# A change to a kernel

A Trainium2 kernel in raw Bass. Each change is traced through the code before it is run; then its result is given, and at the end why.

## The inputs

From the reference program:

~~~python
kernel_name = 'mk_seq_preln_d1_jaxref_r4_a7e169'
~~~

The reference program's inputs, by name, type and shape:

~~~text
L0_attn_x: float32 [4, 512, 512]
L0_attn_w_qkv: float32 [512, 1536]
L0_attn_w_out: float32 [512, 512]
L0_attn_ln_scale: float32 [32]
L0_attn_ln_bias: float32 [32]
L0_ffn_gate_weight: float32 [16, 512]
L0_ffn_expert_bias: float32 [16]
L0_ffn_gate_proj: float32 [16, 256, 512]
L0_ffn_up_proj: float32 [16, 256, 512]
L0_ffn_down_proj: float32 [16, 512, 256]
L0_ffn_shared_gate: float32 [256, 512]
L0_ffn_shared_up: float32 [256, 512]
L0_ffn_shared_down: float32 [512, 256]
~~~

## The kernel

This version passes the check below. Parts that the changes do not touch are left out, as marked.

~~~python
from contextlib import ExitStack
import numpy as np
import concourse.bass as bass
from concourse import mybir
F32 = mybir.dt.float32
F16 = mybir.dt.float16
I32 = mybir.dt.int32
ALU = mybir.AluOpType
ACT = mybir.ActivationFunctionType
AX_X = mybir.AxisListType.X
P = 128
B, N, E = 4, 512, 512
H, D = 16, 32
HG = P // D
NG = H // HG
T = B * N
MB = N // P
EC = E // P
NX, TOPK, NGR, GTOP = 16, 4, 4, 2
GSZ = NX // NGR
FF = 256
FC = FF // P
ROUTE_SCALE = 2.5
# ... lines 24 to 30 stand in the diff
NEG = 1.0e30
class Tile:
    def __init__(self, r, lo):
        self.r, self.lo, self.par = r, lo, lo % 2
    def at(self, d=0):
        return self.lo + d if self.r is None else self.r * 2 + (self.lo + d)
    def plus(self, d):
        return Tile(self.r, self.lo + d)
    def uses(self, d=0):
        return self.lo // 2 + 1 + d if self.r is None else self.r + (self.lo // 2 + 1 + d)
    def is_(self, n):
# ... lines 42 to 47 stand in the diff
        step(Tile(r, lo + 1))
def constants():
    c = {}
    inv = (1.0 / np.float32(10000.0) ** (np.arange(0, D, 2, dtype=np.float32) / np.float32(D))).astype(np.float32)
    t = np.arange(N, dtype=np.float32)[:, None] * inv[None, :]
    cos, sin = np.cos(t).astype(np.float32), np.sin(t).astype(np.float32)
    lay = lambda a: a.reshape(MB, P, D).transpose(1, 0, 2)
# ... lines 55 to 60 stand in the diff
    e = np.arange(NX)
    c["tie16"] = np.tile((e[None, :] < e[:, None]).reshape(1, NX * NX), (P, 1))
    g = np.arange(NGR)
    c["tie4"] = np.tile((g[None, :] < g[:, None]).reshape(1, NGR * NGR), (P, 1))
    c["iota"] = np.tile(np.arange(NCOL)[None, :], (P, 1))
    col = np.arange(NCOL).reshape(CH, P).T
    c["col_piece"] = col % JB
    c["col_onehot"] = (col // JB)[:, :, None] == e[None, None, :]
# ... lines 69 to 93 stand in the diff
        qT = over([NG, N])
        kT = over([NG, N])
# ... lines 96 to 101 stand in the diff
        gwT = sb("gwT", [P, EC, NX])
        ebias = sb("ebias", [P, NX])
        onehot = sb("onehot", [P, TB, TOPK, NX])
        cw = sb("cw", [P, TB, TOPK])
# ... lines 106 to 113 stand in the diff
        tile_hot = sb("tile_hot", [P, CH, RT])
        d16, d16i, d2 = sb("d16", [P, 2, NX]), sb("d16i", [P, 2, NX], I32), sb("d2", [P, 3, CH])
        sl = sb("sl", [P, TB, TOPK])
        att = ExitStack()
        sa = lambda n, s, d=F32: att.enter_context(nc.sbuf_tensor(n, s, d))
        xin = sa("xin", [P, MB, E])
        xres = sa("xres", [P, MB, E])
        vtok = sa("vtok", [P, MB, E])
# ... lines 122 to 124 left out
        s_p4 = sa("s_p4", [P, 2, HG, N])
        st = sa("st", [P, MB, 6])
        mv = sa("mv", [P, MB, 2])
# ... lines 128 to 133 stand in the diff
        sc, bi, mb, rank, ws = (sa(n, [P, MB, NX]) for n in ("sc", "bi", "mb", "rank", "ws"))
        sel = sa("sel", [P, MB, NX])
        gp = sa("gp", [P, 8, MB * NGR * 2])
# ... lines 137 to 142 left out
        ra = s_p4[:].rearrange("p a b n -> p (a b n)")[:, 0:MB * TOPK * P // 2].bitcast(F16).rearrange(
            "p (i r) -> p i r", i=MB * TOPK)
        rb = s_p4[:].rearrange("p a b n -> p (a b n)")[:, 1024:1024 + MB * TOPK * NCOL // 2].bitcast(F16).rearrange(
            "p (i c) -> p i c", i=MB * TOPK)
# ... lines 147 to 168 stand in the diff
        xT_ps, xT_sb, qkv_ps = sem("xT_ps"), sem("xT_sb"), sem("qkv_ps")
        rope_parts, rotated, mean_ready, centred, squares, hvar, hstd, hrstd, qkn_ready = map(sem, (
            "rope_parts", "rotated", "mean_ready", "centred", "squares", "hvar", "hstd", "hrstd", "qkn_ready"))
        v_sb, qkT_ps, qkT_sb = sem("v_sb"), sem("qkT_ps"), sem("qkT_sb")
        scores_ps, sq_done, p4_done, p4_masked, pv_done, att_done = map(sem, (
            "scores_ps", "sq_done", "p4_done", "p4_masked", "pv_done", "att_done"))
        proj_ps, x1_ready, var2, std2, xn2_ready = map(sem, ("proj_ps", "x1_ready", "var2", "std2", "xn2_ready"))
        x2T_ps, x2T_sb, logits_ps, scores_sig, sel_ready, pos_ps, ab_ready, tab_ps = map(sem, (
# ... lines 177 to 203 stand in the diff
            for k, v in cst.items():
                sp.dma_start(C[k][:], v).then_inc(consts_in, 16)
            for j in range(HG):
                if j < 2:
                    sp.dma_start(ln_s[64 * j:64 * j + 64, :], ln_scale[64 * j:64 * j + 64, :]).then_inc(consts_in, 16)
                else:
                    sp.dma_start(ln_b[64 * j - 128:64 * j - 64, :], ln_bias[64 * j - 128:64 * j - 64, :]).then_inc(consts_in, 16)
            sp.dma_start(gwT[:], gate_w).then_inc(consts_in, 16)
            sp.dma_start(ebias[:], expert_bias).then_inc(consts_in, 16)
# ... lines 213 to 279 stand in the diff
        def _(pe):
            pe.wait_ge(consts_in, 16 * NCST)
            pe.wait_ge(memset_done, 1)
            with pe.Fori(0, B) as b:
                for m in range(MB):
# ... lines 285 to 287 left out
                    for c in range(EC):
                        mm = pe.transpose(quad(bank[4 + m % 2])[:, c], xin[:, m, c * P:c * P + P], ident)
                    mm.then_inc(xT_ps, 1)
                pe.wait_ge(wqkv_in, 16)
                def qk_transposes(m):
# ... lines 293 to 295 left out
                    for w in range(2):
                        for g in range(NG):
                            mm = pe.transpose(quad(bank[6 + w])[:, g], qkn[:, w * E + g * P:w * E + g * P + P], ident)
                        mm.then_inc(qkT_ps, 1)
                for m in range(MB):
                    pe.wait_ge(xT_sb, b * MB + (m + 1))
                    for w in range(3):
                        if m:
                            pe.wait_ge(*((rope_parts, b * MB + m) if w < 2 else (v_sb, b * MB + m)))
                        for c in range(EC):
                            mm = pe.matmul(bank[w][:], xnT[:, c, m * P:m * P + P], wqkv[:, c, w * E:w * E + E],
                                           start=(c == 0), stop=(c == EC - 1))
                        mm.then_inc(qkv_ps, 1)
# ... lines 309 to 313 left out
                for i in range(NG * MB + 1):
                    if i < NG * MB:
                        g, kb = divmod(i, MB)
                        for j in range(HG):
                            if i:
                                pe.wait_ge(sq_done, b * (NG * MB * HG) + (HG * (i - 1) + j + 1))
# ... lines 320 to 322 left out
                    if i:
                        g, kb = divmod(i - 1, MB)
                        if kb == 0 and g:
                            pe.wait_ge(att_done, b * NG + g)
                        for j in range(HG):
                            pe.wait_ge(p4_masked, b * (NG * MB * HG) + (HG * (i - 1) + j + 1))
# ... lines 329 to 332 left out
                            mm = pe.matmul(bank[7][r, P * kb:N], ones[:, 0:D], p4,
                                           start=(kb == 0), stop=(kb == MB - 1), skip_group_check=True)
                        mm.then_inc(pv_done, 1)
                pe.wait_ge(wout_in, 16)
                pe.wait_ge(att_done, b * NG + NG)
                for m in range(MB):
                    for g in range(NG):
                        mm = pe.matmul(bank[m][:], attT[:, g, m * P:m * P + P], wout[:, g, :],
                                       start=(g == 0), stop=(g == NG - 1))
                    mm.then_inc(proj_ps, 1)
                def logits(m):
                    pe.wait_ge(x2T_sb, b * MB + (m + 1))
                    for c in range(EC):
                        mm = pe.matmul(bank[6][:, m * NX:m * NX + NX], x2T[:, m % 2, c, :], gwT[:, c, :],
                                       start=(c == 0), stop=(c == EC - 1))
                    return mm
                for m in range(MB):
                    pe.wait_ge(xn2_ready, b * MB + (m + 1))
                    if m >= 2:
                        pe.wait_ge(x2T_sb, b * MB + (m - 1))
                    for c in range(EC):
                        mm = pe.transpose(quad(bank[4 + m % 2])[:, c], xn2[:, m, c * P:c * P + P], ident)
                    mm.then_inc(x2T_ps, 1)
# ... lines 356 to 359 left out
                for m in range(MB):
                    o = bank[7][:, m * NX:m * NX + NX]
                    pe.matmul(o, C["before"][:], sel[:, m, :], start=True, stop=False)
                    mm = pe.matmul(o, ones[:], seen[:, m, :], start=False, stop=True)
                mm.then_inc(pos_ps, 1)
                pe.wait_ge(ab_ready, b + 1)
                for h in range(CH):
                    for i in range(MB * TOPK):
                        mm = pe.matmul(bank[6][:, h * P:h * P + P], rb[:, i, h * P:h * P + P], ra[:, i, :],
                                       start=(i == 0), stop=(i == MB * TOPK - 1))
                mm.then_inc(tab_ps, 1)
            pe.wait_ge(sel_ready, B + 1)
            pe.matmul(bank[7][:, 0:NX], ones[:], seen[:, 0, :], start=True, stop=True).then_inc(count_ps, 1)
            def gather_T(t):
                k = t.par
# ... lines 375 to 420 stand in the diff
            for h in range(CH):
# ... lines 422 to 440 stand in the diff
                for m in range(MB):
                    act.wait_ge(xT_ps, b * MB + (m + 1))
                    act.activation(xnT[:, :, m * P:m * P + P], quad(bank[4 + m % 2]), ACT.Copy).then_inc(xT_sb, 1)
                def qkT(m):
                    for w, dst in enumerate((qT, kT)):
                        act.wait_ge(qkT_ps, b * (2 * MB) + (2 * m + w + 1))
                        act.activation(dst[:, :, m * P:m * P + P], quad(bank[6 + w]), ACT.Identity,
                                       bias=ln_b[:, 0:1], scale=ln_s[:, 0:1]).then_inc(qkT_sb, 1)
                for m in range(MB):
                    act.wait_ge(qkv_ps, b * (3 * MB) + (3 * m + 3))
                    act.activation(vtok[:, m, :], bank[2][:], ACT.Copy).then_inc(v_sb, 1)
# ... lines 452 to 454 left out
                    act.activation(hs[:, 1, :], hs[:, 0, :], ACT.Sqrt, bias=eps[:, 0:1], scale=1.0 / D).then_inc(hstd, 1)
# ... lines 456 to 458 left out
                for i in range(NG * MB):
                    kb = i % MB
                    for j in range(HG):
                        n = HG * i + j
                        act.wait_ge(scores_ps, b * (NG * MB * HG) + (n + 1))
# ... lines 464 to 471 stand in the diff
                act.wait_ge(logits_ps, b + 1)
                act.activation(sc[:].rearrange("p m e -> p (m e)"), bank[6][:, 0:MB * NX], ACT.Sigmoid).then_inc(scores_sig, 1)
            def copy_T(t):
                k = t.par
# ... lines 476 to 504 stand in the diff
                for m in range(MB):
                    pool.wait_ge(rope_parts, b * MB + (m + 1))
                    pool.tensor_tensor(t1[:], t1[:], t2[:], ALU.add).then_inc(rotated, 1)
                    pool.wait_ge(mean_ready, b * MB + (m + 1))
                    pool.tensor_tensor(heads(t1[:]), heads(t1[:]), per_head(hs[:, 0, :]), ALU.subtract).then_inc(centred, 1)
# ... lines 510 to 512 left out
                    pool.tensor_tensor(heads(qkn[:]), heads(t1[:]), per_head(hs[:, 2, :]), ALU.mult).then_inc(qkn_ready, 1)
                for n in range(NG * MB * HG):
                    pool.wait_ge(p4_done, b * (NG * MB * HG) + (n + 1))
                    d = s_p4[:, (n // HG) % 2, n % HG, 0:P]
                    pool.tensor_tensor(d, d, C["causal"][:], ALU.mult).then_inc(p4_masked, 1)
            def step(t):
                k = t.par
                if not t.below(2):
# ... lines 521 to 551 stand in the diff
            dve.wait_ge(memset_done, 1)
            heads = lambda a: a.rearrange("p (h d) -> p h d", d=D)
# ... lines 554 to 560 left out
            def normed(dst, src, ready):
                dve.reciprocal(sd[:], sd[:])
                dve.drain()
# ... lines 564 to 569 stand in the diff
                    norm_stats(m, xin, var1 if m == MB - 1 else None)
                dve.wait_ge(std1, b + 1)
                normed(xin, xin, xn_ready)
                for m in range(MB):
# ... lines 574 to 577 left out
                    for w in range(2):
                        ps, a1, a2 = heads(bank[w][:]), heads(t1[:, w * E:w * E + E]), heads(t2[:, w * E:w * E + E])
                        dve.tensor_tensor(a1, ps, cos, ALU.mult)
                        for h in range(2):
                            lo, hi = h * D // 2, (1 - h) * D // 2
# ... lines 583 to 588 left out
                    dve.tensor_scalar(hs[:, 0, :], hs[:, 0, :], 1.0 / D, None, ALU.mult).then_inc(mean_ready, 1)
                    dve.wait_ge(squares, b * MB + (m + 1))
                    dve.tensor_reduce(hs[:, 0, :], heads(t2[:]), AX_X, ALU.add).then_inc(hvar, 1)
                    dve.wait_ge(hstd, b * MB + (m + 1))
                    dve.reciprocal(hs[:, 2, :], hs[:, 1, :]).then_inc(hrstd, 1)
                def finish(g):
                    dve.wait_ge(pv_done, b * (NG * MB) + (g * MB + MB))
                    dve.reciprocal(rec, bank[7][:])
                    dve.drain()
                    dve.tensor_tensor(attT[:, g, :], bank[6][:], rec, ALU.mult).then_inc(att_done, 1)
                for i in range(NG * MB):
                    kb = i % MB
                    if i >= 2:
                        dve.wait_ge(pv_done, b * (NG * MB) + (i - 1))
                    for j in range(HG):
# ... lines 604 to 609 stand in the diff
                dve.wait_ge(xres_in, b * 16 + 16)
                for m in range(MB):
                    dve.wait_ge(proj_ps, b * MB + (m + 1))
                    dve.tensor_tensor(xres[:, m, :], xres[:, m, :], bank[m][:], ALU.add).then_inc(x1_ready, 1)
                dve.drain()
                for m in range(MB):
# ... lines 616 to 621 stand in the diff
                dve.tensor_tensor(bi[:], sc[:], ebias[:].unsqueeze(1).to_broadcast([P, MB, NX]), ALU.add)
                dve.drain()
# ... lines 624 to 628 left out
                mx = gp[:, 0, 0:n2].rearrange("p (g two) -> p g two", two=2)
# ... lines 630 to 666 left out
                ranks(rank[:], mb[:], NX, C["tie16"][:])
                dve.tensor_scalar(sel[:], rank[:], float(TOPK), None, ALU.is_lt)
# ... lines 669 to 675 stand in the diff
                dve.drain()
                dve.tensor_scalar(tmp4[:, 0:MB], tmp4[:, 0:MB], 1e-20, None, ALU.add)
# ... lines 678 to 726 left out
            nt, base = d16[:, 0, :], d16[:, 1, :]
# ... lines 728 to 753 left out
            dve.tensor_scalar(d2[:, 0, :], d2[:, 0, :], -1.0, None, ALU.add)
            dve.drain()
# ... lines 756 to 812 stand in the diff
    a = {k.replace("L0_", ""): np.asarray(v) for k, v in inputs.items()}
    put = np.ascontiguousarray
# ... lines 815 to 821 stand in the diff
        "w_out": put(a["attn_w_out"].reshape(EC, P, E).transpose(1, 0, 2)),
        "ln_scale": put(np.tile(a["attn_ln_scale"], HG)[:, None]),
# ... lines 824 to 831 stand in the diff
    dram = lambda n, v: nc.dram_tensor(n, v.shape, F32, kind="ExternalInput").ap()
    aps = {k: dram(k, v) for k, v in arrays.items()}
    cst = {k: dram("const_" + k, v) for k, v in consts.items()}
    out = nc.dram_tensor("out", (B, N, E), F32, kind="ExternalOutput").ap()
    build(nc, cst=cst, out=out, **aps)
# ... lines 837 to 839 left out
~~~

## The check

Each version is built for the chip and then run in the instruction-level simulator with its race detector on. The run must end, and the outputs must be finite and agree with the reference within bounds. A version can fail by a data race, a semaphore race, a deadlock, NaN or inf, wrong values, a read of memory that it has not written, or a refusal by the build. The simulator fills memory that was never written with NaN and refuses most reads of bytes that still belong to an earlier tile.

## Change 1, to the kernel above

~~~diff
--- before.py
+++ after.py
@@ -24,7 +24,12 @@
 EPS = 1e-5
 TB = T // P
 RT = T * TOPK // P + NX
-NT = TB + RT
+NT = RT + TB
+XS, WS = 1024.0, 256.0
+HMAX = 4096.0
+NC6 = EC + FC
+HC = NC6 // 2
+PIECE = HC * E // 2
 JB = T // P
 NCOL = NX * JB
 CH = NCOL // P
@@ -42,6 +47,8 @@
         return self.r is None and self.lo == n
     def below(self, n):
         return self.r is None and self.lo < n
+    def shared(self):
+        return self.lo >= RT
 def tile_pairs(eng, lo, hi, step):
     with eng.Fori(0, (hi - lo) // 2) as r:
         step(Tile(r, lo))
@@ -55,6 +62,7 @@
     c["rope_cos"] = lay(np.concatenate([cos, cos], 1))
     c["rope_sin"] = lay(np.concatenate([-sin, sin], 1))
     c["ident"] = np.eye(P)
+    c["ident16"] = np.eye(P)
     i = np.arange(P)
     c["causal"] = i[:, None] <= i[None, :]
     c["before"] = i[:, None] < i[None, :]
@@ -69,25 +77,30 @@
     c["col_id"] = np.repeat((col // JB + 1)[:, :, None], P, 2)
     c["token"] = np.arange(T).reshape(TB, P).T
     return {k: np.ascontiguousarray(v.reshape(P, -1).astype(np.float32)) for k, v in c.items()}
-def build(nc, x, w_qkv, w_out, ln_scale, ln_bias, gate_w, expert_bias, w_gu, w_dn, cst, out):
+def build(nc, x, w_qkv, w_out, ln_scale, ln_bias, gate_w, expert_bias, w_experts, cst, out):
     ctx = ExitStack()
     with ctx:
         sb = lambda n, s, d=F32: ctx.enter_context(nc.sbuf_tensor(n, s, d))
         sem = lambda n: ctx.enter_context(nc.semaphore(n))
         x1_dram = nc.dram_tensor("x1_scratch", [TB, P, E], F32, kind="Internal").ap()
-        xn_dram = nc.dram_tensor("xn_scratch", [T, E], F32, kind="Internal").ap()
-        y_dram = nc.dram_tensor("y_scratch", [NT * P, E], F32, kind="Internal").ap()
+        xn_dram = nc.dram_tensor("xn_scratch", [T, 2 * E], F16, kind="Internal").ap()
+        w16_dram = nc.dram_tensor("w16_scratch", [(NX + 1) * P, 2, NC6, E], F16, kind="Internal").ap()
+        y_dram = nc.dram_tensor("y_scratch", [RT * P, E], F32, kind="Internal").ap()
         EW = EC * 2 * FF
         arena = sb("arena", [P, (NX + 1) * EW])
-        EARLY = 9
-        top = [EARLY * EW]
+        EARLY = 6
+        SPLIT = 3
+        stage = arena[:, EARLY * EW:EARLY * EW + 2 * HC * E].rearrange("p (j n) -> p j n", j=2)
+        halves = arena[:, EARLY * EW + 2 * HC * E:EARLY * EW + 4 * HC * E].bitcast(F16).rearrange(
+            "p (j h n) -> p j h n", j=2, h=2)
+        top = [(EARLY + SPLIT) * EW]
         def over(shape):
             n = int(np.prod(shape))
             a = arena[:, top[0]:top[0] + n]
             top[0] += n
             assert top[0] <= (NX + 1) * EW
             return a.rearrange("p (a b) -> p a b", a=shape[0]) if len(shape) == 2 else a
-        gu = arena[:].rearrange("p (e c n) -> p e c n", e=NX + 1, c=EC)
+        gu = arena[:].bitcast(F16).rearrange("p (e h c n) -> p e h c n", e=NX + 1, h=2, c=EC)
         wqkv = over([EC, 3 * E])
         wout = over([EC, E])
         xnT = over([EC, N])
@@ -96,6 +109,7 @@
         s_sq = over([HG, N])
         C = {k: sb("c_" + k, [P, v.shape[1]]) for k, v in cst.items()}
         ident = C["ident"][:]
+        ident16 = sb("ident16", [P, P], F16)
         ln_s, ln_b = sb("ln_s", [P, 1]), sb("ln_b", [P, 1])
         eps = sb("eps", [P, 1])
         ones = sb("ones", [P, P])
@@ -106,8 +120,8 @@
         pos = sb("pos", [P, TB, TOPK])
         slot_tab = sb("slot_tab", [P, CH, P])
         seen = sb("seen", [P, MB + 1, NX])
-        row_id = sb("row_id", [P, NT], I32)
-        expert_id = sb("expert_id", [P, NT], I32)
+        row_id = sb("row_id", [P, RT], I32)
+        expert_id = sb("expert_id", [P, RT], I32)
         slot_id = sb("slot_id", [P, TB, TOPK], I32)
         oh4 = sb("oh4", [P, MB * TOPK * NX])
         tmp4 = sb("tmp4", [P, MB])
@@ -128,6 +142,7 @@
         sd = sa("sd", [P, MB])
         hs = sa("hs", [P, 3, 2 * H])
         rec = t2[:, 0:N]
+        xn16 = vtok[:].rearrange("p m e -> p (m e)").bitcast(F16).rearrange("p (m h e) -> p m h e", m=MB, h=2)
         xn2 = xin
         attT = xnT
         x2T = t1[:].rearrange("p (k c n) -> p k c n", k=2, c=EC)
@@ -147,22 +162,28 @@
         att.close()
         moe = ExitStack()
         sm = lambda n, s, d=F32: moe.enter_context(nc.sbuf_tensor(n, s, d))
-        xg = sm("xg", [P, 2, E])
+        xg = sm("xg", [P, 2, 2 * EC, P], F16)
         gidx = sm("gidx", [P, 2], I32)
-        xgT = sm("xgT", [P, 2, EC, P])
-        wd = sm("wd", [P, 2, FC, E])
+        xgT = sm("xgT", [P, 2, 2 * EC, P], F16)
+        wd = sm("wd", [P, 2, 2, FC, E], F16)
         sg = sm("sg", [P, 2, FF])
         hh = sm("hh", [P, 2, FF])
-        hT = sm("hT", [P, 2, FC, P])
+        h16 = sm("h16", [P, 2, 2, FF], F16)
+        hsc = sm("hsc", [P, 2, 4])
+        hT = sm("hT", [P, 2, 2 * FC, P], F16)
         yy = sm("yy", [P, 2, E])
-        fin = sm("fin", [P, 2, 2, E])
+        x1r = sm("x1r", [P, 2, E])
         gath = sm("gath", [P, 2, TOPK, E])
         cidx = sm("cidx", [P, 2, TOPK], I32)
-        ccw = sm("ccw", [P, 2, TOPK])
         moe.close()
         bank = [ctx.enter_context(nc.psum_tensor(f"bank{i}", [P, 512], F32)) for i in range(8)]
         quad = lambda bk: bk[:].rearrange("p (c n) -> p c n", c=4)
-        consts_in, wqkv_in, wout_in, early_in, late_in = map(sem, ("consts_in", "wqkv_in", "wout_in", "early_in", "late_in"))
+        oct16 = lambda bk: bk[:].bitcast(F16).rearrange("p (c n) -> p c n", c=8)
+        consts_in, wqkv_in, wout_in, experts_in = map(sem, ("consts_in", "wqkv_in", "wout_in", "experts_in"))
+        stage_in = [sem("stage_in0"), sem("stage_in1")]
+        halves_out = [sem("halves_out0"), sem("halves_out1")]
+        hi_done, lo_done, xhi_done, xn16_ready, hsc_ready = map(sem, (
+            "hi_done", "lo_done", "xhi_done", "xn16_ready", "hsc_ready"))
         xin_in, xres_in, x1_out, xn2_out = map(sem, ("xin_in", "xres_in", "x1_out", "xn2_out"))
         memset_done = sem("memset_done")
         var1, std1, xn_ready = sem("var1"), sem("std1"), sem("xn_ready")
@@ -177,27 +198,29 @@
             "x2T_ps", "x2T_sb", "logits_ps", "scores_sig", "sel_ready", "pos_ps", "ab_ready", "tab_ps"))
         count_ps, tiles_known, ids_ps, ids_ready, slots_ready = map(sem, (
             "count_ps", "tiles_known", "ids_ps", "ids_ready", "slots_ready"))
-        shared_ids, chain = sem("shared_ids"), sem("chain")
+        chain = sem("chain")
         xg_in = [sem("xg_in0"), sem("xg_in1")]
         wd_in = [sem("wd_in0"), sem("wd_in1")]
         y_out = [sem("y_out0"), sem("y_out1")]
         gT_ps, gT_sb, gu_ps, silu_done, h_ready, hT_ps, hT_sb, y_ps, y_sb = map(sem, (
             "gT_ps", "gT_sb", "gu_ps", "silu_done", "h_ready", "hT_ps", "hT_sb", "y_ps", "y_sb"))
-        fin_in = [sem("fin_in0"), sem("fin_in1")]
+        x1r_in = [sem("x1r_in0"), sem("x1r_in1")]
         gath_in = [sem("gath_in0"), sem("gath_in1")]
         fin_out = [sem("fin_out0"), sem("fin_out1")]
-        ccw_ready, fin_ready = sem("ccw_ready"), sem("fin_ready")
+        fin_ready = sem("fin_ready")
         NCST = len(cst) + 6
         block = ctx.enter_context(nc.Block())
-        def over_tiles(eng, step, first_routed=lambda: None):
+        def over_tiles(step):
             for t in range(3):
                 step(Tile(None, t))
-            tile_pairs(eng, 3, TB - 1, step)
-            step(Tile(None, TB - 1))
-            first_routed()
-            step(Tile(None, TB))
-            tile_pairs(eng, TB + 1, NT - 1, step)
+            yield 3, RT - 1
+            step(Tile(None, RT - 1))
+            step(Tile(None, RT))
+            yield RT + 1, NT - 1
             step(Tile(None, NT - 1))
+        def all_tiles(eng, step):
+            for lo, hi in over_tiles(step):
+                tile_pairs(eng, lo, hi, step)
         @block.sync
         def _(sp):
             sp.dma_start(xin[:], x[0]).then_inc(xin_in, 16)
@@ -213,67 +236,88 @@
             sp.dma_start(wqkv, w_qkv).then_inc(wqkv_in, 16)
             sp.dma_start(xres[:], x[0]).then_inc(xres_in, 16)
             sp.dma_start(wout, w_out).then_inc(wout_in, 16)
-            for e in range(EARLY):
-                sp.dma_start(gu[:, e], w_gu[e]).then_inc(early_in, 16)
+            def load_half(n):
+                if n >= 2:
+                    sp.wait_ge(lo_done, 2 * (n - 1))
+                e, j = divmod(n, 2)
+                sp.dma_start(stage[:, j], w_experts[e][:, j]).then_inc(stage_in[j], 16)
+            def store_half(n):
+                sp.wait_ge(lo_done, 2 * (n + 1))
+                e, j = divmod(n, 2)
+                sp.dma_start(w16_dram[e * P:e * P + P, :, HC * j:HC * j + HC, :].rearrange("p h c n -> p h (c n)"),
+                             halves[:, j]).then_inc(halves_out[j], 16)
+            def load_experts(lo, hi):
+                for j in range(2):
+                    sp.wait_ge(halves_out[j], 16 * hi)
+                for e in range(lo, hi):
+                    sp.dma_start(gu[:, e].rearrange("p h c n -> p h (c n)"),
+                                 w16_dram[e * P:e * P + P, :, 0:EC, :].rearrange("p h c n -> p h (c n)")
+                                 ).then_inc(experts_in, 16)
+            NH = 2 * (NX + 1)
+            load_half(0)
+            load_half(1)
+            for n in range(2):
+                store_half(n)
+                load_half(n + 2)
             for b in range(B):
+                for n in range(2 + 8 * b, 10 + 8 * b):
+                    store_half(n)
+                    if n + 2 < NH:
+                        load_half(n + 2)
+                if b == 1:
+                    load_experts(0, EARLY)
                 sp.wait_ge(x1_ready, MB * (b + 1))
                 sp.dma_start(x1_dram[MB * b:MB * b + MB].rearrange("m p e -> p m e"), xres[:]).then_inc(x1_out, 16)
-                sp.wait_ge(xn2_ready, MB * (b + 1))
-                sp.dma_start(xn_dram[N * b:N * b + N].rearrange("(m p) e -> p m e", p=P), xn2[:]).then_inc(xn2_out, 16)
+                sp.wait_ge(xn16_ready, b + 1)
+                sp.dma_start(xn_dram[N * b:N * b + N].rearrange("(m p) e -> p m e", p=P),
+                             xn16.rearrange("p m h e -> p m (h e)")).then_inc(xn2_out, 16)
                 if b + 1 < B:
-                    sp.wait_ge(xn2_out, 16 * (b + 1))
                     sp.wait_ge(x2T_ps, MB * (b + 1))
                     sp.dma_start(xin[:], x[b + 1]).then_inc(xin_in, 16)
                     sp.wait_ge(x1_out, 16 * (b + 1))
                     sp.dma_start(xres[:], x[b + 1]).then_inc(xres_in, 16)
             sp.wait_ge(proj_ps, MB * B)
             sp.wait_ge(tab_ps, B)
-            for e in range(EARLY, NX + 1):
-                sp.dma_start(gu[:, e], w_gu[e]).then_inc(late_in, 16)
+            load_experts(EARLY, NX + 1)
             sp.wait_ge(x1_out, 16 * B)
             sp.wait_ge(xn2_out, 16 * B)
-            sp.wait_ge(shared_ids, 1)
-            def store(t):
-                k = t.par
-                sp.wait_ge(y_sb, t.at(1))
-                sp.dma_start(y_dram[bass.ds(t.at() * P, P), :], yy[:, k]).then_inc(y_out[k], 16)
             def load(t):
                 k = t.par
                 if not t.below(2):
                     sp.wait_ge(y_ps, t.at(-1))
-                e = sp.value_load(expert_id[0:1, bass.ds(t.at(), 1)], min_val=0, max_val=NX)
-                sp.dma_start(wd[:, k].rearrange("p c n -> p (c n)"), w_dn[bass.ds(e * P, P), :]).then_inc(wd_in[k], 16)
+                e = 0
+                if not t.shared():
+                    e = sp.value_load(expert_id[0:1, bass.ds(t.at(), 1)], min_val=0, max_val=NX)
+                sp.dma_start(wd[:, k].rearrange("p h c n -> p h (c n)"),
+                             w16_dram[bass.ds(e * P, P), :, EC:NC6, :].rearrange("p h c n -> p h (c n)")
+                             ).then_inc(wd_in[k], 16)
+                if t.shared():
+                    sp.wait_ge(gT_ps, t.at(-1))
+                    sp.dma_start(xg[:, k].rearrange("p c n -> p (c n)"),
+                                 xn_dram[bass.ds(t.plus(-RT).at() * P, P), :]).then_inc(xg_in[k], 16)
+                    if not (t.is_(RT) or t.is_(RT + 1)):
+                        sp.wait_ge(fin_ready, t.at(-RT - 1))
+                    sp.dma_start(x1r[:, k], x1_dram[bass.ds(t.plus(-RT).at(), 1)].rearrange("m p e -> p (m e)")
+                                 ).then_inc(x1r_in[k], 16)
+            def store(t):
+                k = t.par
+                if t.shared():
+                    sp.wait_ge(fin_ready, t.at(1 - RT))
+                    sp.dma_start(o[bass.ds(t.plus(-RT).at(), 1)].rearrange("m p e -> p (m e)"), yy[:, k]
+                                 ).then_inc(fin_out[k], 16)
+                else:
+                    sp.wait_ge(y_sb, t.at(1))
+                    sp.dma_start(y_dram[bass.ds(t.at() * P, P), :], yy[:, k]).then_inc(y_out[k], 16)
+            def step(t):
+                if not t.is_(NT - 1):
+                    load(t.plus(1))
+                if not t.is_(0):
+                    store(t.plus(-1))
+            o = out.rearrange("b (m p) e -> (b m) p e", p=P)
+            sp.wait_ge(ids_ready, 1)
             load(Tile(None, 0))
-            def step(t):
-                k = t.par
-                if t.is_(NT - 1):
-                    store(t)
-                    return
-                load(t.plus(1))
-                store(t)
-            step(Tile(None, 0))
-            tile_pairs(sp, 1, TB - 1, step)
-            sp.wait_ge(ids_ready, 1)
-            tile_pairs(sp, TB - 1, NT - 1, step)
-            step(Tile(None, NT - 1))
-            for k in range(2):
-                sp.wait_ge(y_out[k], 16 * NT // 2)
-            o = out.rearrange("b (m p) e -> (b m) p e", p=P)
-            def comb_in(m, k):
-                sp.dma_start(fin[:, k, 0], x1_dram[bass.ds(m, 1)].rearrange("m p e -> p (m e)")).then_inc(fin_in[k], 16)
-                sp.dma_start(fin[:, k, 1], y_dram[bass.ds(m * P, P), :]).then_inc(fin_in[k], 16)
-            def comb_out(m, k):
-                sp.wait_ge(fin_ready, m + 1)
-                sp.dma_start(o[bass.ds(m, 1)].rearrange("m p e -> p (m e)"), fin[:, k, 0]).then_inc(fin_out[k], 16)
-            comb_in(0, 0)
-            comb_in(1, 1)
-            with sp.Fori(0, TB // 2 - 1) as r:
-                for k in range(2):
-                    comb_out(2 * r + k, k)
-                    sp.wait_ge(fin_out[k], 16 * r + 16)
-                    comb_in(2 * r + k + 2, k)
-            for k in range(2):
-                comb_out(TB - 2 + k, k)
+            all_tiles(sp, step)
+            store(Tile(None, NT - 1))
             for k in range(2):
                 sp.wait_ge(fin_out[k], 16 * TB // 2)
         @block.tensor
@@ -375,46 +419,49 @@
                 pe.wait_ge(xg_in[k], t.uses() * 16)
                 if not t.below(2):
                     pe.wait_ge(gT_sb, t.at(-1))
-                for c in range(EC):
-                    mm = pe.transpose(quad(bank[k])[:, c], xg[:, k, c * P:c * P + P], ident)
+                for c in range(2 * EC):
+                    mm = pe.transpose(oct16(bank[k])[:, c], xg[:, k, c], ident16[:])
                 mm.then_inc(gT_ps, 1)
-            def gate_up(t, e):
-                k = t.par
-                pe.wait_ge(gT_sb, t.at(1))
-                if not t.below(2):
-                    pe.wait_ge(h_ready, t.at(-1))
-                for c in range(EC):
-                    w = gu[:, 0, c, :] if e is None else gu[:, bass.ds(e, 1), c, :]
-                    mm = pe.matmul(bank[2 + k][:], xgT[:, k, c, :], w, start=(c == 0), stop=(c == EC - 1))
-                mm.then_inc(gu_ps, 1)
-            def down(t):
+            def gate_up(t, e, chunks):
+                k = t.par
+                for c in chunks:
+                    for xh, wh in ((0, 0), (0, 1), (1, 0)):
+                        w = gu[:, 0, wh, c, :] if e is None else gu[:, bass.ds(e, 1), wh, c, :]
+                        mm = pe.matmul(bank[2 + k][:], xgT[:, k, xh * EC + c, :], w,
+                                       start=(c == 0 and xh + wh == 0), stop=(c == EC - 1 and xh == 1))
+                return mm
+            def hidden_T(t):
                 k = t.par
                 pe.wait_ge(h_ready, t.at(1))
                 if not t.below(1):
                     pe.wait_ge(hT_sb, t.at())
-                for c in range(FC):
-                    mm = pe.transpose(bank[4][:, c * P:c * P + P], hh[:, k, c * P:c * P + P], ident)
+                for c in range(2 * FC):
+                    mm = pe.transpose(oct16(bank[4])[:, c], h16[:, k, c // FC, (c % FC) * P:(c % FC) * P + P], ident16[:])
                 mm.then_inc(hT_ps, 1)
+            def down(t):
+                k = t.par
                 pe.wait_ge(hT_sb, t.at(1))
                 pe.wait_ge(wd_in[k], t.uses() * 16)
                 if not t.below(2):
                     pe.wait_ge(y_sb, t.at(-1))
                 for c in range(FC):
-                    mm = pe.matmul(bank[5 + k][:], hT[:, k, c, :], wd[:, k, c, :], start=(c == 0), stop=(c == FC - 1))
+                    for hh_, wh in ((0, 0), (0, 1), (1, 0)):
+                        mm = pe.matmul(bank[5 + k][:], hT[:, k, hh_ * FC + c, :], wd[:, k, wh, c, :],
+                                       start=(c == 0 and hh_ + wh == 0), stop=(c == FC - 1 and hh_ == 1))
                 mm.then_inc(y_ps, 1)
-            def step(t, routed):
-                k = t.par
-                e = pe.value_load(expert_id[0:1, bass.ds(t.at(), 1)], min_val=0, max_val=NX) if routed else None
+            def step(t):
+                e = None if t.shared() else pe.value_load(expert_id[0:1, bass.ds(t.at(), 1)], min_val=0, max_val=NX)
                 if not t.is_(NT - 1):
                     gather_T(t.plus(1))
-                gate_up(t, e)
+                pe.wait_ge(gT_sb, t.at(1))
+                if not t.below(2):
+                    pe.wait_ge(h_ready, t.at(-1))
+                gate_up(t, e, range(EC // 2))
+                if not t.is_(0):
+                    hidden_T(t.plus(-1))
+                gate_up(t, e, range(EC // 2, EC)).then_inc(gu_ps, 1)
                 if not t.is_(0):
                     down(t.plus(-1))
-            pe.wait_ge(early_in, 16 * EARLY)
-            gather_T(Tile(None, 0))
-            for t in range(3):
-                step(Tile(None, t), False)
-            tile_pairs(pe, 3, TB - 3, lambda t: step(t, False))
             pe.wait_ge(tiles_known, 1)
             for h in range(CH):
                 pe.matmul(bank[7][:, 0:RT], slot_tab[:, h, :], tile_hot[:, h, :], start=(h == 0), stop=(h == CH - 1))
@@ -422,19 +469,23 @@
                 mm = pe.matmul(bank[7][:, RT:2 * RT], C["col_id"][:, h * P:h * P + P], tile_hot[:, h, :],
                                start=(h == 0), stop=(h == CH - 1))
             mm.then_inc(ids_ps, 1)
-            step(Tile(None, TB - 3), False)
-            step(Tile(None, TB - 2), False)
-            step(Tile(None, TB - 1), False)
-            pe.wait_ge(late_in, 16 * (NX + 1 - EARLY))
             pe.wait_ge(ids_ready, 1)
-            tile_pairs(pe, TB, NT - 2, lambda t: step(t, True))
-            step(Tile(None, NT - 2), True)
-            step(Tile(None, NT - 1), True)
+            pe.wait_ge(experts_in, 16 * (NX + 1))
+            gather_T(Tile(None, 0))
+            all_tiles(pe, step)
+            hidden_T(Tile(None, NT - 1))
             down(Tile(None, NT - 1))
         @block.scalar
         def _(act):
             act.wait_ge(consts_in, 16 * NCST)
             act.wait_ge(memset_done, 1)
+            def split_hi(j, q):
+                a = slice(q * PIECE, q * PIECE + PIECE)
+                act.activation(halves[:, j, 0, a], stage[:, j, a], ACT.Copy, scale=WS).then_inc(hi_done, 1)
+            for j in range(2):
+                act.wait_ge(stage_in[j], 16)
+                for q in range(2):
+                    split_hi(j, q)
             with act.Fori(0, B) as b:
                 act.wait_ge(var1, b + 1)
                 act.activation(sd[:], mv[:, :, 1], ACT.Sqrt, bias=eps[:, 0:1]).then_inc(std1, 1)
@@ -464,8 +515,16 @@
                         if i:
                             act.wait_ge(p4_done, b * (NG * MB * HG) + (n - HG + 1))
                         act.activation(s_sq[:, j, 0:N - P * kb], bank[j][:, 0:N - P * kb], ACT.Square).then_inc(sq_done, 1)
+                    j, q = i // 2 % 2, i % 2
+                    if q == 0:
+                        act.wait_ge(stage_in[j], b * (16 * MB) + 16 * (i // 4 + 2))
+                        act.wait_ge(halves_out[j], b * (16 * MB) + 16 * (i // 4 + 1))
+                    split_hi(j, q)
                 act.wait_ge(var2, b + 1)
                 act.activation(sd[:], mv[:, :, 1], ACT.Sqrt, bias=eps[:, 0:1]).then_inc(std2, 1)
+                for m in range(MB):
+                    act.wait_ge(xn2_ready, b * MB + (m + 1))
+                    act.activation(xn16[:, m, 0, :], xn2[:, m, :], ACT.Copy, scale=XS).then_inc(xhi_done, 1)
                 for m in range(MB):
                     act.wait_ge(x2T_ps, b * MB + (m + 1))
                     act.activation(x2T[:, m % 2], quad(bank[4 + m % 2]), ACT.Copy).then_inc(x2T_sb, 1)
@@ -476,29 +535,27 @@
                 act.wait_ge(gT_ps, t.at(1))
                 if not t.below(2):
                     act.wait_ge(gu_ps, t.at(-1))
-                act.activation(xgT[:, k], quad(bank[k]), ACT.Copy).then_inc(gT_sb, 1)
+                act.activation(xgT[:, k], oct16(bank[k]), ACT.Copy).then_inc(gT_sb, 1)
             def step(t):
                 k = t.par
                 if not t.is_(NT - 1):
                     copy_T(t.plus(1))
                 act.wait_ge(gu_ps, t.at(1))
                 if not t.below(2):
-                    act.wait_ge(h_ready, t.at(-1))
-                act.activation(sg[:, k], bank[2 + k][:, 0:FF], ACT.Silu).then_inc(silu_done, 1)
+                    act.wait_ge(hsc_ready, t.at(-1))
+                act.activation(sg[:, k], bank[2 + k][:, 0:FF], ACT.Silu, scale=1.0 / (XS * WS)).then_inc(silu_done, 1)
             act.wait_ge(ab_ready, B)
             copy_T(Tile(None, 0))
-            over_tiles(act, step)
+            all_tiles(act, step)
         @block.gpsimd
         def _(pool):
             pool.memset(ones[:], 1.0)
             pool.memset(seen[:, 0, :], 0.0)
             pool.memset(slot_tab[:], 0.0)
             pool.memset(eps[:], EPS)
-            pool.memset(expert_id[:, 0:TB], 0)
             pool.drain()
             pool.memset(tile_hot[:], 0.0).then_inc(memset_done, 1)
             pool.wait_ge(consts_in, 16 * NCST)
-            pool.tensor_copy(row_id[:, 0:TB], C["token"][:]).then_inc(shared_ids, 1)
             heads = lambda a: a.rearrange("p (h d) -> p h d", d=D)
             per_head = lambda a: a.unsqueeze(2).to_broadcast([P, 2 * H, D])
             with pool.Fori(0, B) as b:
@@ -521,31 +578,33 @@
                     pool.wait_ge(gT_ps, t.at(-1))
                 pool.tensor_copy(gidx[:, k:k + 1], row_id[:, bass.ds(t.at(), 1)])
                 pool.drain()
-                pool.indirect_dma_start(out=xg[:, k], out_offset=None, in_=xn_dram,
+                pool.indirect_dma_start(out=xg[:, k].rearrange("p c n -> p (c n)"), out_offset=None, in_=xn_dram,
                                         in_offset=bass.IndirectOffsetOnAxis(ap=gidx[:, k:k + 1], axis=0)
                                         ).then_inc(xg_in[k], 16)
             pool.wait_ge(ab_ready, B)
             pool.wait_ge(xn2_out, 16 * B)
             pool.wait_ge(x1_out, 16 * B)
             pool.wait_ge(tab_ps, B)
-            over_tiles(pool, step, lambda: pool.wait_ge(ids_ready, 1))
-            pool.wait_ge(slots_ready, 1)
-            for k in range(2):
-                pool.wait_ge(y_out[k], 16 * NT // 2)
-            def comb(m, k):
-                pool.tensor_copy(cidx[:, k], slot_id[:, bass.ds(m, 1), :].rearrange("p a k -> p (a k)"))
-                pool.tensor_copy(ccw[:, k], cw[:, bass.ds(m, 1), :].rearrange("p a k -> p (a k)")).then_inc(ccw_ready, 1)
+            pool.wait_ge(ids_ready, 1)
+            for t in range(4):
+                step(Tile(None, t))
+            tile_pairs(pool, 4, RT, step)
+            def gather_slots(t):
+                k = t.par
+                if not (t.is_(0) or t.is_(1)):
+                    pool.wait_ge(fin_ready, t.at(-1))
+                pool.tensor_copy(cidx[:, k], slot_id[:, bass.ds(t.at(), 1), :].rearrange("p a k -> p (a k)"))
                 pool.drain()
                 for c in range(TOPK):
                     pool.indirect_dma_start(out=gath[:, k, c], out_offset=None, in_=y_dram,
                                             in_offset=bass.IndirectOffsetOnAxis(ap=cidx[:, k, c:c + 1], axis=0)
                                             ).then_inc(gath_in[k], 16)
-            comb(0, 0)
-            comb(1, 1)
-            with pool.Fori(1, TB // 2) as r:
-                for k in range(2):
-                    pool.wait_ge(fin_ready, r * 2 + (k - 1))
-                    comb(2 * r + k, k)
+            pool.wait_ge(slots_ready, 1)
+            for k in range(2):
+                pool.wait_ge(y_out[k], 16 * RT // 2)
+            for t in range(2):
+                gather_slots(Tile(None, t))
+            tile_pairs(pool, 2, TB, gather_slots)
         @block.vector
         def _(dve):
             dve.wait_ge(consts_in, 16 * NCST)
@@ -564,6 +623,14 @@
                 for m in range(MB):
                     dve.tensor_scalar(dst[:, m, :], src[:, m, :], mv[:, m, 0:1], sd[:, m:m + 1],
                                       ALU.subtract, ALU.mult).then_inc(ready, 1)
+            def split_lo(j, q):
+                a = slice(q * PIECE, q * PIECE + PIECE)
+                dve.scalar_tensor_tensor(out=halves[:, j, 1, a], in0=stage[:, j, a], scalar=WS, in1=halves[:, j, 0, a],
+                                         op0=ALU.mult, op1=ALU.subtract).then_inc(lo_done, 1)
+            dve.tensor_copy(ident16[:], C["ident16"][:]).then_inc(chain, 1)
+            for n in range(4):
+                dve.wait_ge(hi_done, n + 1)
+                split_lo(n // 2, n % 2)
             with dve.Fori(0, B) as b:
                 dve.wait_ge(xin_in, b * 16 + 16)
                 for m in range(MB):
@@ -604,6 +671,8 @@
                         dve.wait_ge(sq_done, b * (NG * MB * HG) + (HG * i + j + 1))
                         s2 = s_sq[:, j, 0:N - P * kb]
                         dve.tensor_tensor(s_p4[:, i % 2, j, 0:N - P * kb], s2, s2, ALU.mult).then_inc(p4_done, 1)
+                    dve.wait_ge(hi_done, b * (NG * MB) + (4 + i + 1))
+                    split_lo(i // 2 % 2, i % 2)
                     if i and kb == 0:
                         finish(i // MB - 1)
                 finish(NG - 1)
@@ -616,6 +685,11 @@
                     norm_stats(m, xres, var2 if m == MB - 1 else None)
                 dve.wait_ge(std2, b + 1)
                 normed(xn2, xres, xn2_ready)
+                for m in range(MB):
+                    dve.wait_ge(xhi_done, b * MB + (m + 1))
+                    i = dve.scalar_tensor_tensor(out=xn16[:, m, 1, :], in0=xn2[:, m, :], scalar=XS, in1=xn16[:, m, 0, :],
+                                                 op0=ALU.mult, op1=ALU.subtract)
+                i.then_inc(xn16_ready, 1)
                 fl = lambda a: a.rearrange("p m e -> p (m e)")
                 dve.tensor_copy(tok4[:], C["token"][:, bass.ds(b * MB, MB)])
                 dve.wait_ge(scores_sig, b + 1)
@@ -669,7 +743,7 @@
                 dve.drain()
                 for m in range(MB):
                     dve.tensor_tensor(seen[:, m + 1, :], seen[:, m, :], sel[:, m, :], ALU.add).then_inc(chain, 1)
-                    dve.wait_ge(chain, b * MB + (m + 1))
+                    dve.wait_ge(chain, b * MB + (m + 2))
                 dve.tensor_tensor(ws[:], sc[:], sel[:], ALU.mult).then_inc(sel_ready, 1)
                 dve.drain()
                 dve.tensor_reduce(tmp4[:, 0:MB], ws[:], AX_X, ALU.add)
@@ -756,57 +830,72 @@
             for h in range(CH):
                 k = dve.tensor_scalar(tile_hot[:, h, :], C["iota"][:, 0:RT], d2[:, 0, h:h + 1], None, ALU.is_equal)
             k.then_inc(tiles_known, 1)
-            def ids():
-                dve.wait_ge(ids_ps, 1)
-                dve.tensor_copy(row_id[:, TB:NT], bank[7][:, 0:RT])
-                dve.tensor_copy(expert_id[:, TB:NT], bank[7][:, RT:2 * RT]).then_inc(ids_ready, 1)
-                for m in range(TB):
-                    o = oh4[:, 0:TOPK * NX].rearrange("p (k e) -> p k e", k=TOPK)
-                    dve.tensor_tensor(o, onehot[:, m], base.unsqueeze(1).to_broadcast([P, TOPK, NX]), ALU.mult)
-                    dve.drain()
-                    dve.tensor_reduce(sl[:, m, :], o, AX_X, ALU.add)
-                    dve.drain()
-                dve.tensor_scalar(sl[:], sl[:], float(P), float(T), ALU.mult, ALU.add)
-                dve.drain()
-                dve.tensor_tensor(sl[:], sl[:], pos[:], ALU.add)
-                dve.drain()
-                dve.tensor_copy(slot_id[:], sl[:]).then_inc(slots_ready, 1)
-            def finish_h(t):
-                k = t.par
-                dve.wait_ge(hT_ps, t.at(1))
-                dve.tensor_copy(hT[:, k].rearrange("p c n -> p (c n)"), bank[4][:, 0:FF]).then_inc(hT_sb, 1)
-                dve.wait_ge(y_ps, t.at(1))
-                if not t.below(2):
-                    dve.wait_ge(y_out[k], t.uses(-1) * 16)
-                dve.tensor_copy(yy[:, k], bank[5 + k][:]).then_inc(y_sb, 1)
-            def step(t):
-                k = t.par
+            dve.wait_ge(ids_ps, 1)
+            dve.tensor_copy(row_id[:], bank[7][:, 0:RT])
+            dve.tensor_copy(expert_id[:], bank[7][:, RT:2 * RT]).then_inc(ids_ready, 1)
+            for m in range(0, TB, MB):
+                o = oh4[:].rearrange("p (m k e) -> p m k e", m=MB, k=TOPK)
+                dve.tensor_tensor(o, onehot[:, m:m + MB], base.unsqueeze(1).unsqueeze(1).to_broadcast(
+                    [P, MB, TOPK, NX]), ALU.mult)
+                dve.drain()
+                dve.tensor_reduce(sl[:, m:m + MB, :], o, AX_X, ALU.add)
+                dve.drain()
+            dve.scalar_tensor_tensor(out=sl[:], in0=sl[:], scalar=float(P), in1=pos[:], op0=ALU.mult, op1=ALU.add)
+            dve.drain()
+            dve.tensor_copy(slot_id[:], sl[:]).then_inc(slots_ready, 1)
+            def hidden(t):
+                k = t.par
+                h, mx = hh[:, k], hsc[:, k, 0:1]
                 dve.wait_ge(silu_done, t.at(1))
+                dve.tensor_tensor(h, sg[:, k], bank[2 + k][:, FF:2 * FF], ALU.mult).then_inc(hsc_ready, 1)
+                dve.drain()
+                dve.tensor_reduce(mx, h, AX_X, ALU.max, apply_absolute_value=True)
+                dve.drain()
+                dve.tensor_scalar(hsc[:, k, 1:2], mx, 1e-30, 1.0 / HMAX, ALU.max, ALU.mult)
+                dve.drain()
+                dve.reciprocal(hsc[:, k, 2:3], hsc[:, k, 1:2])
+                dve.tensor_scalar(hsc[:, k, 3:4], hsc[:, k, 1:2], 1.0 / (XS * WS * WS), None, ALU.mult)
                 if not t.below(2):
                     dve.wait_ge(hT_ps, t.at(-1))
-                dve.tensor_tensor(hh[:, k], sg[:, k], bank[2 + k][:, FF:2 * FF], ALU.mult).then_inc(h_ready, 1)
-                if not t.is_(0):
-                    finish_h(t.plus(-1))
-            for t in range(3):
-                step(Tile(None, t))
-            tile_pairs(dve, 3, TB - 3, step)
-            ids()
-            tile_pairs(dve, TB - 3, NT - 1, step)
-            step(Tile(None, NT - 1))
-            finish_h(Tile(None, NT - 1))
-            with dve.Fori(0, TB // 2) as r:
-                for k in range(2):
-                    dve.wait_ge(fin_in[k], r * 32 + 32)
-                    dve.tensor_tensor(fin[:, k, 0], fin[:, k, 0], fin[:, k, 1], ALU.add)
+                dve.tensor_scalar(h, h, hsc[:, k, 2:3], None, ALU.mult)
+                dve.drain()
+                dve.tensor_copy(h16[:, k, 0], h)
+                dve.drain()
+                dve.tensor_tensor(h16[:, k, 1], h, h16[:, k, 0], ALU.subtract).then_inc(h_ready, 1)
+            def output(t):
+                k = t.par
+                dve.wait_ge(hT_ps, t.at(1))
+                dve.tensor_copy(hT[:, k], oct16(bank[4])[:, 0:2 * FC]).then_inc(hT_sb, 1)
+                if t.shared():
+                    s = t.plus(-RT)
+                    dve.wait_ge(x1r_in[k], s.uses() * 16)
+                    if s.is_(0) or s.is_(1):
+                        dve.wait_ge(y_out[k], 16 * RT // 2)
+                    else:
+                        dve.wait_ge(fin_out[k], s.uses(-1) * 16)
+                    dve.wait_ge(y_ps, t.at(1))
+                    dve.scalar_tensor_tensor(out=yy[:, k], in0=bank[5 + k][:], scalar=hsc[:, k, 3:4], in1=x1r[:, k],
+                                             op0=ALU.mult, op1=ALU.add).then_inc(y_sb, 1)
                     dve.drain()
-                    dve.wait_ge(gath_in[k], r * 16 * TOPK + 16 * TOPK)
-                    dve.wait_ge(ccw_ready, 2 * r + k + 1)
+                    dve.wait_ge(gath_in[k], s.uses() * (16 * TOPK))
                     for c in range(TOPK):
                         if c:
                             dve.drain()
-                        i = dve.scalar_tensor_tensor(out=fin[:, k, 0], in0=gath[:, k, c], scalar=ccw[:, k, c:c + 1],
-                                                     in1=fin[:, k, 0], op0=ALU.mult, op1=ALU.add)
+                        i = dve.scalar_tensor_tensor(out=yy[:, k], in0=gath[:, k, c], in1=yy[:, k],
+                                                     scalar=cw[:, bass.ds(s.at(), 1), c:c + 1].rearrange("p a k -> p (a k)"),
+                                                     op0=ALU.mult, op1=ALU.add)
                     i.then_inc(fin_ready, 1)
+                    return
+                if not t.below(2):
+                    dve.wait_ge(y_out[k], t.uses(-1) * 16)
+                dve.wait_ge(y_ps, t.at(1))
+                dve.tensor_scalar(yy[:, k], bank[5 + k][:], hsc[:, k, 3:4], None, ALU.mult).then_inc(y_sb, 1)
+            def step(t):
+                hidden(t)
+                if not t.is_(0):
+                    output(t.plus(-1))
+            all_tiles(dve, step)
+            output(Tile(None, NT - 1))
 def kernel(**inputs):
     import concourse.bacc as bacc
     from concourse.bass_utils import run_bass_kernel_spmd
@@ -815,7 +904,9 @@
     gate = np.concatenate([a["ffn_shared_gate"][None], a["ffn_gate_proj"]])
     up = np.concatenate([a["ffn_shared_up"][None], a["ffn_up_proj"]])
     down = np.concatenate([a["ffn_shared_down"][None], a["ffn_down_proj"]])
-    gu = np.concatenate([gate, up], 1)
+    gu = np.concatenate([gate, up], 1).transpose(0, 2, 1).reshape(NX + 1, EC, P, 2 * FF)
+    dn = down.transpose(0, 2, 1).reshape(NX + 1, FC, P, E)
+    chunks = np.concatenate([gu, dn], 1).transpose(0, 2, 1, 3)
     arrays = {
         "x": put(a["attn_x"].reshape(B, MB, P, E).transpose(0, 2, 1, 3)),
         "w_qkv": put(a["attn_w_qkv"].reshape(EC, P, 3 * E).transpose(1, 0, 2)),
@@ -824,8 +915,7 @@
         "ln_bias": put(np.tile(a["attn_ln_bias"], HG)[:, None]),
         "gate_w": put(a["ffn_gate_weight"].T.reshape(EC, P, NX).transpose(1, 0, 2)),
         "expert_bias": put(np.tile(a["ffn_expert_bias"][None, :], (P, 1))),
-        "w_gu": put(gu.transpose(0, 2, 1).reshape(NX + 1, EC, P, 2 * FF).transpose(0, 2, 1, 3)),
-        "w_dn": put(down.transpose(0, 2, 1).reshape(NX + 1, FC, P, E).transpose(0, 2, 1, 3).reshape((NX + 1) * P, FC * E)),
+        "w_experts": put(chunks.reshape(NX + 1, P, 2, HC * E)),
     }
     consts = constants()
     nc = bacc.Bacc("TRN2", target_bir_lowering=False, num_devices=1)
~~~

### Trace

1. Hunks in order.
   - Constants: NT = RT + TB, so routed tiles are 0..79 and shared tiles 80..95 (RT = 64 + 16 = 80, TB = 16). New HC = 3, PIECE = 768, and `shared()`.
   - `ident16` is added. DRAM scratch `xn_dram` becomes F16, and `w16_dram` is new and F16.
   - The arena gets `stage` and `halves`; `gu` becomes F16; `xn16` aliases `vtok`.
   - MoE buffers become F16 pairs, `hsc` and `x1r` are new, and there are new semaphores.
   - SP: expert halves are loaded, split and stored. The `xn2_out` wait before the `xin` reload is gone. Shared tiles load `xg` by plain DMA.
   - PE: `gate_up` is split around `hidden_T`, and `down(t-1)` comes last in `step`.
   - ACT: `split_hi` and `xhi_done`. Pool: gathers only tiles 0..79, then slots.
   - DVE: `split_lo`, `xn16`, shifted `chain` counts, `hidden`, `output`.

2. Arena. EARLY*EW = 12288 floats. `stage` takes 12288..15360, `halves` 15360..18432, and `top` starts at 9*2048 = 18432. One expert in F16 is 2*4*512 = 4096 halves = 2048 floats = EW. The ranges are disjoint.

3. Can the half-splitting stall? `load_half(n)` waits lo_done 2(n-1). Half n = 2 + 8b + i//2.
   - b=0, i=0: ACT waits stage_in[0] 32 (load 2, issued in the prologue) and halves_out[0] 16 (store 0).
   - b=0, i=4: needs load 4, issued after store 2, which needs lo_done 6 = 4 + 2. DVE reaches 6 after i=1.
   - b=3, i=12: waits stage_in[0] 192 + 80 = 272 = 17*16, and there are 17 loads per j.
   - SP stores 2..9, 10..17, 18..25 and 26..33, which is NH = 34 in all. This part progresses.

4. `load_experts(0, 6)` at b=1 waits 96 per parity. Store 7 of a parity is issued only after ACT saw store 6 complete, so the count cannot be borrowed. The late call waits 272, `proj_ps` and `tab_ps`, so stage and halves are no longer in use.

5. Is `chain` consistent? The `ident16` copy adds 1, and the first `seen` add brings it to 2, against a wait of b*MB + m + 2 = 2. It matches. PE reads `ident16` only after `tiles_known`, which DVE raises later.

6. `xn16` lies over `vtok`. SP stores it with `.then_inc(xn2_out, 16)`, then reloads `xin` after `x2T_ps` only. In the next batch ACT writes `vtok` after `qkv_ps`. Does any semaphore order that write after the store's read? The printed waits lead to `xin_in`, not to `xn2_out`. Both DMAs have 128 outer partitions and use one queue. The Trainium skill's DMA page says a later descriptor's completion on one queue of an engine guarantees that the earlier one has finished reading, which softens the hazard on silicon. It remains a possible data race.

7. DVE `hidden`: `dve.reciprocal(hsc[:, k, 2:3], ...)`, then a `tensor_scalar` into column 3, then `dve.tensor_scalar(h, h, hsc[:, k, 2:3], ...)` with no drain. The only wait between is `hT_ps`, which does not cover the reciprocal. The skill's VectorE page reports stale pointer scalars for consecutive ops and that one intervening DVE op removes the staleness. This is a possible race report, not a certain wrong value.

8. PSUM use in the MoE. `oct16(bank[k])` holds 8*128 F16 = 2048 bytes, one bank. `hidden_T` writes bank 4 while bank 2+k accumulates, so the banks are distinct. Start falls on (c=0, hi, hi) and stop on c=3, xh=1. `hT_sb` and `h_ready` guard reuse.

9. First tiles. Pool gathers 0 and 1 freely, and later tiles wait `gT_ps`. PE gathers tile 0, then step(0) gathers 1 and runs gate_up(0). Step(1) does gather_T(2), gate_up(1) with hidden_T(0), then down(0), giving y_ps = 1. SP `load(2)` waits y_ps 1. It supplies only `wd`, which PE needs at down(2) in step(3), so there is slack. Routed tiles proceed.

10. Middle trip, t = 40. Gather_T(41) needs Pool's gather, gated by gT_ps ≥ 40 (tile 39 transposed, in step 38). Nothing in that chain depends on `y_ps`.

11. Boundary to the shared tiles. Pool's last step is `tile_pairs(pool, 4, RT, step)`, ending at tile 79. So who fills `xg` for tile 80? SP does, inside `load(t)`, in this order: `sp.wait_ge(y_ps, t.at(-1))`, the `wd` DMA, `sp.wait_ge(gT_ps, t.at(-1))`, then the `xg` DMA. For `Tile(None, 80)`, t.at(-1) = 79, so SP first needs y_ps ≥ 79.

12. Which PE instruction makes y_ps 79? `down` is the only incrementer: down(0) gives 1, so down(78) gives 79. `down(t.plus(-1))` with t = 79 closes PE step(79). That same step opens with `gather_T(t.plus(1))`, i.e. tile 80, whose first wait is `pe.wait_ge(xg_in[k], t.uses() * 16)` with uses = 80//2 + 1 = 41, so 656 on xg_in[0]. Even tiles 0..78 give 40 increments of 16, i.e. 640. The missing 16 come only from SP's `xg` DMA.

13. Could the state be passed another way? After step(78), down(77) has left y_ps = 78. SP in step(79) is at load(80), waiting for 79. PE in step(79) is at gather_T(80), waiting for 656. PE issues in program order, so down(78) cannot run before that wait clears. Pool has finished tile 79 and moves on to `slots_ready` and `y_out`. It adds nothing to xg_in. ACT waits on PE for tile 80 in `copy_T`, and DVE waits on ACT for tile 79. The circle is SP → y_ps → PE → xg_in → SP.

14. Remaining spots. For tile 82 the same shape recurs (y_ps 81 against down(80) at the end of step(81)). The `xg_in` handover from Pool to SP is ordered by gT_ps. The `fin_ready`, `x1r_in` and `fin_out` counts are consistent in themselves: tile 82 waits fin_ready 1, raised by output(80).

15. Weighing. Steps 6 and 7 are possible race reports, each softened by a hardware ordering fact. Step 13 is a closed wait circle that holds on every schedule, since no timing lets SP see y_ps = 79. The forecast is that the run stops at tile 80 with PE and SP waiting on each other.

Verdict before the run: it deadlocks (chance of passing: 3 in 100).

### Result

The version failed with a data race.

~~~text
RaceCondition: Single-core race (core 0)
READ(hsc) without proper synchronization with prior op WRITE(hsc) which is DVE instruction #1022, but this READ is only synchronized with DVE instructions through #1021.
Prior Instruction I-3772 : DVE Reciprocal out=[dt.float32@hsc_set+2:[[8, 128], [1, 1]]] in=[dt.float32@hsc_set+1:[[8, 128], [1, 1]]] 
Current Instruction I-3774 : DVE TensorScalarPtr out=[dt.float32@hh_set:[[512, 128], [1, 256]]] in=[dt.float32@hh_set:[[512, 128], [1, 256]], dt.float32@hsc_set+2:[[8, 128], [1, 1]]] op0=AluOpType.mult reverse0=False op1=AluOpType.bypass reverse1=False apply_transpose=False is_tensor_scalar_addr=False is_scalar_tensor_tensor=False is_tensor_tensor_scan=False negate_second_output=False 
~~~

## Trying a fix

Step 7: I-3772, DVE #1022, writes column 2 of `hsc`; I-3774 reads it, synchronized only through #1021. A drain or a semaphore wait must separate them. Step 13's `xg` circle needs moving ahead of `y_ps`; `output` skips its `y_out` wait because looped `s.is_(0)` is false.

~~~diff
--- before.py
+++ after.py
@@ -284,4 +284,8 @@
             def load(t):
                 k = t.par
+                if t.shared():
+                    sp.wait_ge(gT_ps, t.at(-1))
+                    sp.dma_start(xg[:, k].rearrange("p c n -> p (c n)"),
+                                 xn_dram[bass.ds(t.plus(-RT).at() * P, P), :]).then_inc(xg_in[k], 16)
                 if not t.below(2):
                     sp.wait_ge(y_ps, t.at(-1))
@@ -293,7 +297,4 @@
                              ).then_inc(wd_in[k], 16)
                 if t.shared():
-                    sp.wait_ge(gT_ps, t.at(-1))
-                    sp.dma_start(xg[:, k].rearrange("p c n -> p (c n)"),
-                                 xn_dram[bass.ds(t.plus(-RT).at() * P, P), :]).then_inc(xg_in[k], 16)
                     if not (t.is_(RT) or t.is_(RT + 1)):
                         sp.wait_ge(fin_ready, t.at(-RT - 1))
@@ -856,4 +857,5 @@
                 dve.reciprocal(hsc[:, k, 2:3], hsc[:, k, 1:2])
                 dve.tensor_scalar(hsc[:, k, 3:4], hsc[:, k, 1:2], 1.0 / (XS * WS * WS), None, ALU.mult)
+                dve.drain()
                 if not t.below(2):
                     dve.wait_ge(hT_ps, t.at(-1))
@@ -870,8 +872,6 @@
                     s = t.plus(-RT)
                     dve.wait_ge(x1r_in[k], s.uses() * 16)
-                    if s.is_(0) or s.is_(1):
-                        dve.wait_ge(y_out[k], 16 * RT // 2)
-                    else:
-                        dve.wait_ge(fin_out[k], s.uses(-1) * 16)
+                    dve.wait_ge(y_out[k], 16 * RT // 2)
+                    dve.wait_ge(fin_out[k], s.uses(-1) * 16)
                     dve.wait_ge(y_ps, t.at(1))
                     dve.scalar_tensor_tensor(out=yy[:, k], in0=bank[5 + k][:], scalar=hsc[:, k, 3:4], in1=x1r[:, k],
~~~

The drain puts the reciprocal's write before its reader. With `xg` loaded first, SP needs only gT_ps 79 for tile 80, raised in PE step(78), so PE reaches down(78) and y_ps 79. The `y_out` wait of 640 is met by stores that precede output(80) and output(81); `fin_out` then waits for 0. The remaining risk is a fault in the routed or shared tiles that the early stop hid, or a numerical bound missed by the F16 split. Chance of passing: 77 in 100.

The patched version stopped with an error in the simulator.

~~~text
RuntimeError: Attempt to update semaphore #161 xg_in0 but it's being used by a software dma
~~~

### A second try, on top of the first

The `hsc` race no longer shows; another fault that it hid does. The message says that #161 `xg_in0` is being used by a software DMA when something tries to update it. Pool's `indirect_dma_start` into `xg` increments `xg_in[k]` for tiles 0 to 79, which the Trainium skill's DMA page calls SWDGE. The change also lets SP's plain `dma_start`, an HWDGE transfer, increment `xg_in[k]` for tiles 80 to 95, so tile 80 is its first update of `xg_in0`. The first try moved that line but kept its semaphore. One repair is to give SP's loads their own pair, and PE must then wait on it for shared tiles, counting from tile 80. `xg_in` is the only pair with both kinds of issuer in the printed lines; `x1r_in` and `gath_in` have one each.

~~~diff
--- before.py
+++ after.py
@@ -201,4 +201,5 @@
         chain = sem("chain")
         xg_in = [sem("xg_in0"), sem("xg_in1")]
+        xs_in = [sem("xs_in0"), sem("xs_in1")]
         wd_in = [sem("wd_in0"), sem("wd_in1")]
         y_out = [sem("y_out0"), sem("y_out1")]
@@ -287,5 +288,5 @@
                     sp.wait_ge(gT_ps, t.at(-1))
                     sp.dma_start(xg[:, k].rearrange("p c n -> p (c n)"),
-                                 xn_dram[bass.ds(t.plus(-RT).at() * P, P), :]).then_inc(xg_in[k], 16)
+                                 xn_dram[bass.ds(t.plus(-RT).at() * P, P), :]).then_inc(xs_in[k], 16)
                 if not t.below(2):
                     sp.wait_ge(y_ps, t.at(-1))
@@ -418,5 +419,8 @@
             def gather_T(t):
                 k = t.par
-                pe.wait_ge(xg_in[k], t.uses() * 16)
+                if t.shared():
+                    pe.wait_ge(xs_in[k], t.plus(-RT).uses() * 16)
+                else:
+                    pe.wait_ge(xg_in[k], t.uses() * 16)
                 if not t.below(2):
                     pe.wait_ge(gT_sb, t.at(-1))
~~~

Each semaphore now has one kind of issuer. PE waits 16 on `xs_in[0]` for tile 80 and 32 for tile 82, which in the rolled loop is `r` + 2 uses at `r` = 0; tile 95 waits 128, and SP adds 8 times 16 per parity. `xg_in` ends at 640, waited for by tiles 78 and 79. Two more semaphores should fit. What remains is an unseen fault in the shared tiles' combine or in the bounds. Chance of passing: 82 in 100.

The patched version passed the check.

The run confirms the drain and separate `xs_in` together; the move that opens the `xg` circle was not run alone, nor was the patched version run on a chip. The patch cures the faults. No run proves the extra `y_out` wait needed. The first forecast's "raised in PE step(78)" is false: `gather_T(78)` raises gT_ps 79 in step(77).

## Why change 1 failed

The rule that decides the race comes from its message: on VectorE a same-engine read needs synchronization with the write, and program order is not enough. The Trainium skill's VectorE page likewise says that its DRAIN after each op does not make a same-engine read-after-write safe. Before the change there was no `hsc`: `hh` came from one `tensor_tensor`, with no scalar pointer computed just before.

The second fault's rule comes from the second message: a semaphore that a software DMA uses may not be updated by the plain DMA that SP issues. Ordering the handover does not lift that. Before the change Pool gathered the rows of the shared tiles too, so `xg_in` had one kind of issuer.

Harm on a chip from the `hsc` pair is unclear. The VectorE page measured stale `[P,1]` scalars between consecutive ops, and says one intervening DVE op removes the staleness. One such op stands here, but this pair was not run on a chip.

The trace in hindsight. Step 7 quoted the exact pair and the missing drain, then closed it as "a possible race report, not a certain wrong value". That let a chip measurement answer for the race detector. The check fails on a reported race whether or not a value would come out wrong, and `hidden` has this one in its first call, on every schedule, long before tile 80. Step 15 then ranked it below the hang. Step 7 also spoke of the `hT_ps` wait without noting that tiles 0 and 1 skip it.

The wait circle of steps 11 to 13 recounts correctly, but no run met it: both tries had already moved the row DMA ahead of the `y_ps` wait. Step 14 cleared the handover of `xg_in` from Pool to SP by order alone and missed that the two issuers are of different kinds, which stopped the second run.

Step 6's suspicion falls. The store of `xn16` and the later load of `xin` both have 128 outer partitions, so both use the same 16 rings of SP's queue. Within one ring a later packet's write comes after an earlier packet's read, and the full `xin_in` count covers all 16. ACT's next write of `vtok` comes after that count.

The trace also passed over `s.is_(0) or s.is_(1)` in `output`. Tiles 80 and 81 reach it inside the rolled loop, where `is_` is false, so the `y_out` wait was never built. Before the write of `yy`, `y_ps` 81 already follows `gather_T(82)`, whose row load SP issues on the same queue after the stores of tiles 78 and 79. The wait in the patched version therefore states an order that the rings likely gave already.

To carry over. When a change adds a chain of small Vector ops, find for each operand that an earlier op of the chain wrote, scalar pointers included, the drain or semaphore wait after its write; an unrelated op between them does not satisfy the race detector. Rank such a gap by the first trip that reaches it, ahead of a hang at a later tile. When a load moves to another engine, check also that its semaphore is not one that a software DMA uses.
